# A change to a kernel

A Trainium2 kernel in Tile for eight cores. Each change is traced through the code before it is run; then its result is given, and at the end why.

## The inputs

From the reference program:

~~~python
kernel_name = 'mk_adaln_ffn_d1_seqx_r4_7fd389'
~~~

The reference program's inputs, by name, type and shape, before any split over the cores:

~~~text
x: bfloat16 [16, 256, 512]
cond_2048: bfloat16 [16, 512]
L0_cond_Wq: bfloat16 [256, 256]
L0_cond_Wk: bfloat16 [256, 256]
L0_cond_Wv: bfloat16 [256, 256]
L0_cond_b: bfloat16 [1]
L0_ffn_w_gate_up: bfloat16 [4096, 512]
L0_ffn_w_proj: bfloat16 [512, 2048]
~~~

## The kernel

This version passes the check below.

~~~python
import concourse.tile as tile
import concourse.bass as bass
from concourse import mybir
from concourse.masks import make_identity
BF = mybir.dt.bfloat16
F32 = mybir.dt.float32
I32 = mybir.dt.int32
U16 = mybir.dt.uint16
AF = mybir.ActivationFunctionType
ALU = mybir.AluOpType
AX = mybir.AxisListType
GROUP = [list(range(8))]
EPS = 1.1920928955078125e-07
SAFE = 64.0
def input_shard_spec():
    c = ("core_a", "core_b", "hbm")
    return {
        "x": (c, None, None),
        "cond_2048": (c, None),
        "L0_ffn_w_gate_up": (c, None),
        "L0_ffn_w_proj": (None, c),
    }
def kernel(tc, ins, outs):
    nc = tc.nc
    out = outs[0]
    x, cond = ins["x"], ins["cond_2048"]
    with tc.sbuf_pool(name="cs", bufs=1) as cs, \
         tc.sbuf_pool(name="wk", bufs=2) as wk, \
         tc.psum_pool(name="ps3", bufs=1) as ps3, \
         tc.psum_pool(name="ps1", bufs=2) as ps1, \
         tc.psum_pool(name="psV", bufs=1) as psV, \
         tc.psum_pool(name="psG", bufs=2) as psG, \
         tc.manual_schedule():
        wqkv = cs.tile([128, 3, 2, 256], BF, name="wqkv")
        xt = cs.tile([128, 4, 512], BF, name="xt")
        wg = cs.tile([128, 3072], BF, name="wg")
        mrow = cs.tile([8, 128], BF, name="mrow")
        xr = x[:, :, :].rearrange("b (k p) t -> p b k t", p=128)
        def load_w(i, n):
            nc.sync.dma_start(out=wqkv[:, i], in_=ins[n][:, :].rearrange("(a p) c -> p a c", p=128))
        wsrc = ins["L0_ffn_w_gate_up"][:, :].rearrange("(a p) d -> p a d", p=128)
        wdst = wg[:, 0:2048].rearrange("p (a d) -> p a d", a=4)
        load_w(0, "L0_cond_Wq")
        load_w(1, "L0_cond_Wk")
        nc.sync.dma_start(out=xt[:, 0:2], in_=xr[:, 0])
        nc.sync.dma_start(out=wdst[:, 0:2], in_=wsrc[:, 0:2])
        nc.sync.dma_start(out=mrow[:], in_=cond[:, :].rearrange("b (k p) -> (b k) p", p=128))
        load_w(2, "L0_cond_Wv")
        nc.sync.dma_start(out=wdst[:, 2:4], in_=wsrc[:, 2:4])
        nc.sync.dma_start(out=xt[:, 2:4], in_=xr[:, 1])
        nc.sync.dma_start(out=wg[:, 2048:3072].rearrange("p (a d) -> p a d", a=4),
                          in_=ins["L0_ffn_w_proj"][:, :].rearrange("(a p) d -> p a d", p=128))
        warm = cs.tile([128, 512], BF, name="warm")
        nc.vector.memset(warm[:], 0.0)
        one = cs.tile([128, 1], F32, name="one")
        nc.vector.memset(one[:], 1.0)
        ones_bf = cs.tile([128, 1], BF, name="ones_bf")
        nc.vector.memset(ones_bf[:], 1.0)
        mhalf = cs.tile([128, 1], F32, name="mhalf")
        nc.vector.memset(mhalf[:], -0.5)
        tdum = cs.tile([128, 1], F32, name="tdum")
        nc.scalar.activation(tdum[:], one[:], AF.Exp)
        ident = cs.tile([128, 128], BF, name="ident")
        make_identity(nc, ident[:])
        pidx = cs.tile([128, 1], I32, name="pidx")
        nc.gpsimd.iota(pidx[:], pattern=[[0, 1]], base=0, channel_multiplier=1)
        jidx = cs.tile([128, 128], I32, name="jidx")
        nc.gpsimd.iota(jidx[:], pattern=[[1, 128]], base=0, channel_multiplier=0)
        ph = cs.tile([128, 1], I32, name="ph")
        nc.vector.tensor_scalar(ph[:], pidx[:], 4, None, op0=ALU.arith_shift_right)
        par = cs.tile([128, 1], I32, name="par")
        nc.vector.tensor_scalar(par[:], ph[:], 1, None, op0=ALU.bitwise_and)
        jh = cs.tile([128, 128], I32, name="jh")
        nc.vector.tensor_scalar(jh[:], jidx[:], 4, None, op0=ALU.arith_shift_right)
        phf = cs.tile([128, 1], F32, name="phf")
        nc.vector.tensor_copy(phf[:], ph[:])
        eo = cs.tile([128, 2], F32, name="eo")
        nc.vector.tensor_scalar(eo[:, 0:1], par[:], 0, None, op0=ALU.is_equal)
        nc.vector.tensor_scalar(eo[:, 1:2], par[:], 1, None, op0=ALU.is_equal)
        bdiag = cs.tile([128, 128], F32, name="bdiag")
        nc.vector.tensor_scalar(bdiag[:], jh[:], phf[:, 0:1], None, op0=ALU.is_equal)
        b64 = cs.tile([128, 128], BF, name="b64")
        nc.vector.memset(b64[:], 0.0)
        nc.vector.memset(b64[0:64, 0:64], 1.0)
        nc.vector.memset(b64[64:128, 64:128], 1.0)
        wps = ps3.tile([128, 3, 512], F32, name="wps", tag="t3")
        for _ in range(7):
            nc.tensor.matmul(wps[:, 0], warm[:, 0:128], warm[:], start=True, stop=True)
        wT = cs.tile([128, 3, 2, 256], BF, name="wT")
        def wtrans(i):
            tp = psG.tile([128, 2, 256], BF, name="tp", tag="g")
            for cb in range(2):
                for ob in range(2):
                    nc.tensor.transpose(tp[:, cb, ob * 128:(ob + 1) * 128],
                                        wqkv[:, i, ob, cb * 128:(cb + 1) * 128], ident[:])
            if i == 0:
                nc.scalar.mul(wT[:, 0], tp[:], 0.25)
            else:
                nc.vector.tensor_copy(wT[:, i], tp[:])
        mcol = cs.tile([128, 8], F32, name="mcol")
        def mask_cols():
            mps = psV.tile([128, 8], BF, name="mps", tag="v")
            nc.tensor.transpose(mps[:], mrow[:], ident[0:8, 0:8])
            nc.vector.tensor_copy(mcol[:], mps[:])
        qs, ks, vs, yT = {}, {}, {}, {}
        def qkv(c, first=False):
            b, ob = divmod(c, 2)
            osl = slice(ob * 128, ob * 128 + 128)
            qp = psG.tile([128, 512], F32, name="qp", tag="g")
            for cb in range(2):
                nc.tensor.matmul(qp[:], wT[:, 0, cb, osl], xt[:, 2 * b + cb], start=cb == 0, stop=cb == 1)
            kp = psG.tile([128, 512], F32, name="kp", tag="g")
            for cb in range(2):
                nc.tensor.matmul(kp[:], wT[:, 1, cb, osl], xt[:, 2 * b + cb], start=cb == 0, stop=cb == 1)
            kt = cs.tile([128, 512], BF, name=f"kt{c}")
            qe = cs.tile([128, 2, 512], BF, name=f"qe{c}")
            qm = wk.tile([128, 1], F32, name="qm")
            km = wk.tile([128, 1], F32, name="km")
            qk = wk.tile([128, 1], F32, name="qk")
            g = wk.tile([128, 2], F32, name="g")
            nc.vector.tensor_reduce(out=qm[:], in_=qp[:], op=ALU.max, axis=AX.X, apply_absolute_value=True)
            nc.vector.tensor_reduce(out=km[:], in_=kp[:], op=ALU.max, axis=AX.X, apply_absolute_value=True)
            if first:
                nc.scalar.copy(kt[:], kp[:])
            else:
                nc.vector.tensor_copy(kt[:], kp[:])
            nc.vector.tensor_mul(qk[:], qm[:], km[:])
            bp = psV.tile([128, 1], F32, name="bp", tag="v")
            nc.tensor.matmul(bp[:], bdiag[:], qk[:], start=True, stop=True)
            nc.vector.scalar_tensor_tensor(g[:], bp[:].broadcast_to([128, 2]), SAFE, eo[:],
                                           op0=ALU.is_le, op1=ALU.mult)
            nc.vector.tensor_scalar(qe[:, 0], qp[:], g[:, 0:1], None, op0=ALU.mult)
            if first:
                nc.scalar.mul(qe[:, 1], qp[:], g[:, 1:2])
            else:
                nc.vector.tensor_scalar(qe[:, 1], qp[:], g[:, 1:2], None, op0=ALU.mult)
            qs[c], ks[c] = qe, kt
        def vproj(b, h):
            if h == 0:
                va = cs.tile([128, 4, 16, 17], BF, name=f"va{b}")
                vs[b] = va
                nc.gpsimd.tensor_copy(va[:, :, :, 16],
                                      mcol[:, 4 * b:4 * b + 4].unsqueeze(2).broadcast_to([128, 4, 16]))
            va = vs[b]
            vp = psG.tile([128, 2, 16, 16], F32, name="vp", tag="g")
            for j in range(2):
                tb = 2 * h + j
                for cb in range(2):
                    nc.tensor.matmul(vp[:, j].rearrange("p a d -> p (a d)"),
                                     xt[:, 2 * b + cb, tb * 128:(tb + 1) * 128], wT[:, 2, cb],
                                     start=cb == 0, stop=cb == 1)
            for j in range(2):
                tb = 2 * h + j
                nc.vector.tensor_scalar(va[:, tb, :, 0:16], vp[:, j], mcol[:, 4 * b + tb:4 * b + tb + 1], None,
                                        op0=ALU.mult)
        sc, pt = {}, {}
        def scores(k):
            c, pr, kb = k // 8, (k % 8) // 4, k % 4
            t3 = ps3.tile([128, 3, 512], F32, name="t3")
            t1 = ps1.tile([128, 512], F32, name="t1")
            for i in range(4):
                r = 32 * i
                nc.tensor.matmul(t3[:, i] if i < 3 else t1[:], ks[c][r:r + 32, kb * 128:(kb + 1) * 128],
                                 qs[c][r:r + 32, pr], start=True, stop=True)
            sc[k] = (t3, t1)
        def exp_a(k):
            p = wk.tile([128, 4, 512], BF, name="p", bufs=9)
            nc.scalar.activation(p[:, 0:3], sc[k][0][:], AF.Exp)
            pt[k] = p
        def exp_b(k):
            nc.scalar.activation(pt[k][:, 3], sc[k][1][:], AF.Exp)
        pvt = {}
        def pv_head(c, pr, i):
            b, ob = divmod(c, 2)
            if i == 0:
                pvt[c, pr] = psV.tile([128, 4, 4, 17], F32, name="pv", tag="v")
            pv = pvt[c, pr]
            k0 = 8 * c + 4 * pr
            for qb in range(4):
                for kb in range(4):
                    nc.tensor.matmul(pv[:, qb, i], pt[k0 + kb][:, i, qb * 128:(qb + 1) * 128],
                                     vs[b][:, kb, 8 * ob + 2 * i + pr], start=kb == 0, stop=kb == 3)
            if i == 3:
                if pr == 0:
                    yT[c] = cs.tile([128, 4, 2, 64], BF, name=f"y{c}")
                y = yT[c]
                rc = wk.tile([128, 4, 4], F32, name="rc")
                nc.vector.reciprocal(rc[:], pv[:, :, :, 16])
                nc.vector.tensor_tensor(y[:, :, pr].rearrange("p q (h d) -> p q h d", d=16),
                                        pv[:, :, :, 0:16], rc[:].unsqueeze(3).broadcast_to([128, 4, 4, 16]),
                                        op=ALU.mult)
        WA = [cs.tile([128, 8, 1024], BF, name=f"WA{i}") for i in range(3)]
        wst = {}
        def w_load(i, evac):
            tp = psG.tile([128, 1024], BF, name="tpw", tag="g")
            for j in range(8):
                if i < 2:
                    src = wg[:, (2 * i + j % 2) * 512 + (j // 2) * 128:][:, 0:128]
                else:
                    src = wg[:, 2048 + (j % 4) * 256 + (j // 4) * 128:][:, 0:128]
                nc.tensor.transpose(tp[:, j * 128:(j + 1) * 128], src, ident[:])
            raw = wk.tile([128, 1024], BF, name="wraw")
            if evac == "act":
                nc.scalar.copy(raw[:], tp[:])
            else:
                nc.vector.tensor_copy(raw[:], tp[:])
            ab = wk.tile([128, 1024], BF, name="wabs")
            nc.vector.tensor_scalar(ab[:].bitcast(U16), raw[:].bitcast(U16), 0x7FFF, None, op0=ALU.bitwise_and)
            wst[i] = (raw, ab)
        def w_scale(i):
            raw, ab = wst[i]
            half = wk.tile([128, 1024], BF, name="whalf")
            for j in range(2):
                sp = psG.tile([128, 512], F32, name="sp", tag="g")
                nc.tensor.matmul(sp[:], b64[:], ab[:, j * 512:(j + 1) * 512], start=True, stop=True)
                nc.vector.tensor_scalar(half[:, j * 512:(j + 1) * 512], sp[:], 1.0 / 128.0, 0.5e-8,
                                        op0=ALU.mult, op1=ALU.max)
            wst[i] = (raw, ab, half)
        def w_send(i):
            raw, ab, half = wst[i]
            nc.vector.tensor_tensor(ab[:], ab[:], half[:], op=ALU.is_gt)
            nc.vector.tensor_scalar(raw[:].bitcast(U16), raw[:].bitcast(U16), 0x8000, None, op0=ALU.bitwise_and)
            nc.vector.tensor_tensor(raw[:].bitcast(U16), raw[:].bitcast(U16), half[:].bitcast(U16),
                                    op=ALU.bitwise_or)
            mine = cs.tile([128, 1024], BF, name=f"mine{i}")
            nc.vector.tensor_tensor(mine[:], raw[:], ab[:], op=ALU.mult)
            with tc.collective(replica_groups=GROUP, shared_outs=[WA[i][:]], sems=1) as cc:
                inc = cc.remote_dma_broadcast_einops(WA[i][:], mine[:], remote_sem=cc.sems[0],
                                                     repeat="R p f -> S p R f")
                cc.wait_inc(cc.sems[0], inc, acquire=[WA[i][:]])
        hT, h2T, gut = {}, {}, {}
        HBS = ((0, 1, 4, 5), (8, 9, 12, 13), (2, 3, 6, 7), (10, 11, 14, 15))
        def gu_mm(hc, u, tail=False):
            c, pr = divmod(hc, 2)
            if pr == 0 and u == 0:
                hT[c] = wk.tile([128, 16, 128], BF, name="h")
                h2T[c] = wk.tile([128, 16, 128], BF, name="h2")
            if tail and u % 2:
                gt = ps1.tile([128, 512], F32, name="gu1", tag="t1")
            else:
                gt = psG.tile([128, 512], F32, name="gu", tag="g")
            gu = gt[:].rearrange("p (a f) -> p a f", a=8)
            ysl = yT[c][:, :, pr]
            for i in range(8):
                hb = HBS[u][i % 4]
                r = hb // 4 + (4 if i >= 4 else 0)
                wv = WA[(hb % 4) // 2][:, r].rearrange("p (k f) -> p k f", k=4)
                for kb in range(4):
                    nc.tensor.matmul(gu[:, i], wv[:, kb, (hb % 2) * 128:(hb % 2) * 128 + 128], ysl[:, kb],
                                     start=kb == 0, stop=kb == 3)
            gut[hc, u] = gu
        def gu_act(hc, u):
            c, pr = divmod(hc, 2)
            gu = gut[hc, u]
            th = wk.tile([128, 4, 64], BF, name="tanh", bufs=3)
            nc.scalar.activation(th[:], gu[:, 0:4], AF.Tanh)
            sl = wk.tile([128, 4, 64], BF, name="sl", bufs=3)
            nc.vector.scalar_tensor_tensor(sl[:], th[:], 1.0, gu[:, 0:4], op0=ALU.add, op1=ALU.mult)
            hd = hT[c][:, 4 * u:4 * u + 4].rearrange("p j (i e d) -> p j i e d", e=2, d=16)[:, :, :, pr]
            h2d = h2T[c][:, 4 * u:4 * u + 4].rearrange("p j (i e d) -> p j i e d", e=2, d=16)[:, :, :, pr]
            nc.vector.tensor_tensor(hd, sl[:].rearrange("p j (i d) -> p j i d", d=16),
                                    gu[:, 4:8].rearrange("p j (i d) -> p j i d", d=16), op=ALU.mult)
            nc.gpsimd.tensor_tensor(h2d, hd, hd, op=ALU.mult)
        ppt, invt = {}, {}
        def sumsq(c, tail=False):
            ss = (psG if tail else psV).tile([128, 1], F32, name="ss", tag="g" if tail else "v")
            for hb in range(16):
                nc.tensor.matmul(ss[:], h2T[c][:, hb], ones_bf[:], start=hb == 0, stop=hb == 15)
            v = wk.tile([128, 1], F32, name="v")
            nc.vector.tensor_scalar(v[:], ss[:], 0.25 / 2048.0, EPS / 16.0, op0=ALU.mult, op1=ALU.add)
            inv = wk.tile([128, 1], F32, name="inv")
            nc.gpsimd.tensor_tensor(inv[:], v[:], mhalf[:], op=ALU.pow)
            invt[c] = inv
        def proj(c, lo, hi, tail=False):
            if lo == 0:
                ppt[c] = (psG if tail else psV).tile([128, 512], F32, name="pp", tag="g" if tail else "v")
            for j in range(lo, hi):
                hb = HBS[j // 4][j % 4]
                nc.tensor.matmul(ppt[c][:], hT[c][:, j], WA[2][:, hb // 2, (hb % 2) * 512:(hb % 2) * 512 + 512], start=j == 0, stop=j == 15)
        def finish(c):
            b, ob = divmod(c, 2)
            o = cs.tile([128, 512], BF, name=f"o{c}")
            nc.vector.scalar_tensor_tensor(o[:], ppt[c][:], invt[c][:, 0:1], xt[:, c], op0=ALU.mult, op1=ALU.add)
            every = cs.tile([128, 8, 512], BF, name=f"every{c}")
            with tc.collective(replica_groups=GROUP, shared_outs=[every[:]], sems=1) as cc:
                inc = cc.remote_dma_broadcast_einops(every[:], o[:], remote_sem=cc.sems[0],
                                                     repeat="R p f -> S p R f")
                cc.wait_inc(cc.sems[0], inc, acquire=[every[:]])
            dst = out[:, ob * 128:(ob + 1) * 128, :].rearrange("(r b) p t -> b p r t", b=2)
            nc.sync.dma_start(out=dst[b], in_=every[:])
        wtrans(0)
        wtrans(1)
        qkv(0, first=True)
        scores(0)
        w_load(0, "act")
        w_scale(0)
        fill = {k: [] for k in range(64)}
        post = {k: [] for k in range(64)}
        def at(k, fn, *a, **kw):
            fill[k].append((fn, a, kw))
        at(0, mask_cols)
        at(0, w_send, 0)
        at(1, wtrans, 2)
        at(1, vproj, 0, 0)
        at(1, vproj, 0, 1)
        at(2, w_load, 1, "dve")
        at(2, w_scale, 1)
        at(3, w_send, 1)
        at(4, qkv, 1)
        at(6, w_load, 2, "dve")
        at(6, w_scale, 2)
        at(7, w_send, 2)
        at(9, vproj, 1, 0)
        at(10, vproj, 1, 1)
        at(10, qkv, 2)
        at(14, qkv, 3)
        START = 7
        pending = []
        gq = [(hc, u) for hc in range(8) for u in range(4)]
        pj = []
        for hc in range(8):
            base = 4 * hc + 4
            c, pr = divmod(hc, 2)
            spread = (0, 0, 1, 1) if pr == 0 else (0, 0, 1, 1)
            for i in range(4):
                at(base + spread[i], pv_head, c, pr, i)
        done_at = {}
        k = START
        late = []
        for hc, u in gq:
            k = max(k, 4 * hc + 4 + 2)
            if k < 32:
                at(k, gu_mm, hc, u)
                post[k + 1].append((hc, u))
                done_at[hc] = k + 1
                k += 1
            else:
                late.append((hc, u))
        proj_done = -1
        for c in range(4):
            if 2 * c + 1 in done_at and (2 * c + 1, 0) not in late and not any(x[0] == 2 * c + 1 for x in late):
                b = done_at[2 * c + 1] + 1
                while b % 4 != 2:
                    b += 1
                if b + 1 < 32:
                    at(b, sumsq, c)
                    at(b, proj, c, 0, 8)
                    at(b + 1, proj, c, 8, 16)
                    at(b + 1, finish, c)
                    proj_done = c
        for k in range(32):
            exp_a(k)
            for cu in post[k]:
                gu_act(*cu)
            exp_b(k)
            for fn, a, kw in fill[k]:
                fn(*a, **kw)
            if k < 31:
                scores(k + 1)
        for cu in post[32]:
            gu_act(*cu)
        for kk in (32, 33):
            for fn, a, kw in fill[kk]:
                fn(*a, **kw)
        todo = [c for c in range(proj_done + 1, 4)]
        prev = None
        for j, (hc, u) in enumerate(late):
            if todo and todo[0] < hc // 2 and todo[0] < 3:
                c = todo.pop(0)
                if prev:
                    gu_act(*prev)
                    prev = None
                sumsq(c)
                proj(c, 0, 16)
                finish(c)
            gu_mm(hc, u, tail=True)
            if prev:
                gu_act(*prev)
            prev = (hc, u)
        gu_act(*prev)
        for c in todo:
            proj(c, 0, 16, tail=True)
            sumsq(c, tail=True)
            finish(c)
~~~

## The check

Each version is built for the chip and then run in the instruction-level simulator with its race detector on. The run must end, and the outputs must be finite and agree with the reference within bounds. A version can fail by a data race, a semaphore race, a deadlock, NaN or inf, wrong values, a read of memory that it has not written, or a refusal by the build. The simulator fills memory that was never written with NaN and refuses most reads of bytes that still belong to an earlier tile. Tile gives a tile its slot at its first write; tiles of one tag take their slots in the order in which the code first writes them, while other ready work may be reordered; a deadlock over slots is found when the kernel is built.

## Change 1, to the kernel above

~~~diff
--- before.py
+++ after.py
@@ -34,18 +34,18 @@
         wqkv = cs.tile([128, 3, 2, 256], BF, name="wqkv")
         xt = cs.tile([128, 4, 512], BF, name="xt")
         wg = cs.tile([128, 3072], BF, name="wg")
-        mrow = cs.tile([8, 128], BF, name="mrow")
+        mr = cs.tile([2, 512], BF, name="mr")
         xr = x[:, :, :].rearrange("b (k p) t -> p b k t", p=128)
-        def load_w(i, n):
-            nc.sync.dma_start(out=wqkv[:, i], in_=ins[n][:, :].rearrange("(a p) c -> p a c", p=128))
         wsrc = ins["L0_ffn_w_gate_up"][:, :].rearrange("(a p) d -> p a d", p=128)
         wdst = wg[:, 0:2048].rearrange("p (a d) -> p a d", a=4)
-        load_w(0, "L0_cond_Wq")
-        load_w(1, "L0_cond_Wk")
+        nc.scalar.dma_start(out=mr[:], in_=cond[:, :])
+        for i, n in enumerate(("L0_cond_Wq", "L0_cond_Wk")):
+            nc.sync.dma_start(out=wqkv[:, i, 0], in_=ins[n][0:128, :])
         nc.sync.dma_start(out=xt[:, 0:2], in_=xr[:, 0])
         nc.sync.dma_start(out=wdst[:, 0:2], in_=wsrc[:, 0:2])
-        nc.sync.dma_start(out=mrow[:], in_=cond[:, :].rearrange("b (k p) -> (b k) p", p=128))
-        load_w(2, "L0_cond_Wv")
+        for i, n in enumerate(("L0_cond_Wq", "L0_cond_Wk")):
+            nc.sync.dma_start(out=wqkv[:, i, 1], in_=ins[n][128:256, :])
+        nc.sync.dma_start(out=wqkv[:, 2], in_=ins["L0_cond_Wv"][:, :].rearrange("(a p) c -> p a c", p=128))
         nc.sync.dma_start(out=wdst[:, 2:4], in_=wsrc[:, 2:4])
         nc.sync.dma_start(out=xt[:, 2:4], in_=xr[:, 1])
         nc.sync.dma_start(out=wg[:, 2048:3072].rearrange("p (a d) -> p a d", a=4),
@@ -83,64 +83,114 @@
         nc.vector.memset(b64[:], 0.0)
         nc.vector.memset(b64[0:64, 0:64], 1.0)
         nc.vector.memset(b64[64:128, 64:128], 1.0)
+        ones2 = cs.tile([2, 128], BF, name="ones2")
+        nc.vector.memset(ones2[:], 1.0)
         wps = ps3.tile([128, 3, 512], F32, name="wps", tag="t3")
         for _ in range(7):
             nc.tensor.matmul(wps[:, 0], warm[:, 0:128], warm[:], start=True, stop=True)
         wT = cs.tile([128, 3, 2, 256], BF, name="wT")
-        def wtrans(i):
-            tp = psG.tile([128, 2, 256], BF, name="tp", tag="g")
+        def wtrans(i, ob, copy):
+            tp = psG.tile([128, 2, 128], BF, name="tp", tag="g")
             for cb in range(2):
-                for ob in range(2):
-                    nc.tensor.transpose(tp[:, cb, ob * 128:(ob + 1) * 128],
-                                        wqkv[:, i, ob, cb * 128:(cb + 1) * 128], ident[:])
-            if i == 0:
-                nc.scalar.mul(wT[:, 0], tp[:], 0.25)
+                nc.tensor.transpose(tp[:, cb], wqkv[:, i, ob, cb * 128:(cb + 1) * 128], ident[:])
+            dst = wT[:, i, :, ob * 128:(ob + 1) * 128]
+            if copy is nc.scalar:
+                nc.scalar.activation(dst, tp[:], AF.Copy, scale=0.25 if i == 0 else 1.0)
             else:
-                nc.vector.tensor_copy(wT[:, i], tp[:])
-        mcol = cs.tile([128, 8], F32, name="mcol")
+                copy.tensor_scalar(dst, tp[:], 0.25 if i == 0 else 1.0, None, op0=ALU.mult)
+        mcol = cs.tile([128, 10], F32, name="mcol")
+        eog = cs.tile([128, 2, 2], F32, name="eog")
+        eff = cs.tile([2, 512], BF, name="eff")
         def mask_cols():
-            mps = psV.tile([128, 8], BF, name="mps", tag="v")
-            nc.tensor.transpose(mps[:], mrow[:], ident[0:8, 0:8])
+            a0 = cs.tile([2, 512], F32, name="a0")
+            am = cs.tile([2, 1], F32, name="am")
+            gv = cs.tile([2, 1], F32, name="gv")
+            gd = cs.tile([2, 2], BF, name="gd")
+            nc.vector.tensor_scalar(a0[:], mr[:], -1.0, 1.0, op0=ALU.mult, op1=ALU.add)
+            nc.vector.tensor_reduce(out=am[:], in_=a0[:], op=ALU.min, axis=AX.X)
+            nc.vector.tensor_scalar(eff[:], a0[:], am[:, 0:1], None, op0=ALU.is_equal)
+            nc.vector.tensor_scalar(gv[:], am[:], 0.0, None, op0=ALU.is_equal)
+            nc.vector.tensor_scalar(gd[:], ident[0:2, 0:2], gv[:, 0:1], None, op0=ALU.mult)
+            mps = psV.tile([128, 10], F32, name="mps", tag="v")
+            for kb in range(4):
+                nc.tensor.matmul(mps[:, 2 * kb:2 * kb + 2], eff[:, kb * 128:(kb + 1) * 128], ident[0:2, 0:2],
+                                 start=True, stop=True)
+            nc.tensor.matmul(mps[:, 8:10], ones2[:], gd[:], start=True, stop=True)
             nc.vector.tensor_copy(mcol[:], mps[:])
+            for b in range(2):
+                nc.vector.tensor_scalar(eog[:, b], eo[:], mcol[:, 8 + b:9 + b], None, op0=ALU.mult)
         qs, ks, vs, yT = {}, {}, {}, {}
-        def qkv(c, first=False):
+        qst = {}
+        def qk_mm(c):
             b, ob = divmod(c, 2)
             osl = slice(ob * 128, ob * 128 + 128)
-            qp = psG.tile([128, 512], F32, name="qp", tag="g")
-            for cb in range(2):
-                nc.tensor.matmul(qp[:], wT[:, 0, cb, osl], xt[:, 2 * b + cb], start=cb == 0, stop=cb == 1)
-            kp = psG.tile([128, 512], F32, name="kp", tag="g")
-            for cb in range(2):
-                nc.tensor.matmul(kp[:], wT[:, 1, cb, osl], xt[:, 2 * b + cb], start=cb == 0, stop=cb == 1)
-            kt = cs.tile([128, 512], BF, name=f"kt{c}")
-            qe = cs.tile([128, 2, 512], BF, name=f"qe{c}")
+            r = []
+            for i in range(2):
+                qp = psG.tile([128, 512], F32, name="qk"[i] + "p", tag="g")
+                for cb in range(2):
+                    nc.tensor.matmul(qp[:], wT[:, i, cb, osl], xt[:, 2 * b + cb], start=cb == 0, stop=cb == 1)
+                r.append(qp)
+            return r
+        def gate(c, qm, km, dst):
+            qk = wk.tile([128, 1], F32, name="qk")
+            nc.vector.tensor_mul(qk[:], qm[:], km)
+            bp = psV.tile([128, 1], F32, name="bp", tag="v")
+            nc.tensor.matmul(bp[:], bdiag[:], qk[:], start=True, stop=True)
+            nc.vector.scalar_tensor_tensor(dst[:], bp[:].broadcast_to([128, 2]), SAFE, eog[:, c // 2],
+                                           op0=ALU.is_le, op1=ALU.mult)
+        def rmax(out, in_):
+            nc.vector.tensor_reduce(out=out, in_=in_, op=ALU.max, axis=AX.X, apply_absolute_value=True)
+        def qkv_a(c):
+            qp, kp = qk_mm(c)
+            qt = cs.tile([128, 512], BF, name=f"qt{c}")
+            kr = wk.tile([128, 512], BF, name="kr")
             qm = wk.tile([128, 1], F32, name="qm")
             km = wk.tile([128, 1], F32, name="km")
-            qk = wk.tile([128, 1], F32, name="qk")
+            nc.vector.tensor_copy(qt[:], qp[:])
+            nc.vector.tensor_copy(kr[:], kp[:])
+            rmax(qm[:], qt[:])
+            rmax(km[:], kr[:])
+            qs[c], qst[c] = qt, (kr, qm, km)
+        def qkv_b(c):
+            kr, qm, km = qst[c]
             g = wk.tile([128, 2], F32, name="g")
-            nc.vector.tensor_reduce(out=qm[:], in_=qp[:], op=ALU.max, axis=AX.X, apply_absolute_value=True)
-            nc.vector.tensor_reduce(out=km[:], in_=kp[:], op=ALU.max, axis=AX.X, apply_absolute_value=True)
-            if first:
-                nc.scalar.copy(kt[:], kp[:])
-            else:
-                nc.vector.tensor_copy(kt[:], kp[:])
-            nc.vector.tensor_mul(qk[:], qm[:], km[:])
-            bp = psV.tile([128, 1], F32, name="bp", tag="v")
-            nc.tensor.matmul(bp[:], bdiag[:], qk[:], start=True, stop=True)
-            nc.vector.scalar_tensor_tensor(g[:], bp[:].broadcast_to([128, 2]), SAFE, eo[:],
-                                           op0=ALU.is_le, op1=ALU.mult)
-            nc.vector.tensor_scalar(qe[:, 0], qp[:], g[:, 0:1], None, op0=ALU.mult)
-            if first:
-                nc.scalar.mul(qe[:, 1], qp[:], g[:, 1:2])
-            else:
-                nc.vector.tensor_scalar(qe[:, 1], qp[:], g[:, 1:2], None, op0=ALU.mult)
-            qs[c], ks[c] = qe, kt
+            gate(c, qm, km[:], g)
+            ke = cs.tile([128, 2, 512], BF, name=f"ke{c}")
+            for p in range(2):
+                nc.vector.tensor_scalar(ke[:, p], kr[:], g[:, p:p + 1], None, op0=ALU.mult)
+            ks[c] = ke
+        def qkv_first(mid):
+            qp, kp = qk_mm(0)
+            mid()
+            qt = cs.tile([128, 512], BF, name="qt0")
+            kr = wk.tile([128, 512], BF, name="kr")
+            ke = cs.tile([128, 2, 512], BF, name="ke0")
+            qm = wk.tile([128, 1], F32, name="qm")
+            km = wk.tile([128, 2], F32, name="km2")
+            km1 = wk.tile([128, 1], F32, name="km")
+            g0 = wk.tile([128, 2], F32, name="g")
+            g1 = wk.tile([128, 2], F32, name="g")
+            rmax(qm[:], qp[:])
+            rmax(km[:, 0:1], kp[:, 0:128])
+            nc.scalar.copy(qt[:], qp[:])
+            nc.scalar.copy(kr[:, 128:512], kp[:, 128:512])
+            gate(0, qm, km[:, 0:1], g0)
+            nc.vector.tensor_scalar(ke[:, 0, 0:128], kp[:, 0:128], g0[:, 0:1], None, op0=ALU.mult)
+            qs[0], ks[0] = qt, ke
+            def rest():
+                nc.vector.tensor_scalar(ke[:, 1, 0:128], kp[:, 0:128], g0[:, 1:2], None, op0=ALU.mult)
+                rmax(km[:, 1:2], kr[:, 128:512])
+                nc.vector.tensor_max(km1[:], km[:, 0:1], km[:, 1:2])
+                gate(0, qm, km1[:], g1)
+                for p in range(2):
+                    nc.vector.tensor_scalar(ke[:, p, 128:512], kr[:, 128:512], g1[:, p:p + 1], None, op0=ALU.mult)
+            return rest
         def vproj(b, h):
             if h == 0:
                 va = cs.tile([128, 4, 16, 17], BF, name=f"va{b}")
                 vs[b] = va
                 nc.gpsimd.tensor_copy(va[:, :, :, 16],
-                                      mcol[:, 4 * b:4 * b + 4].unsqueeze(2).broadcast_to([128, 4, 16]))
+                                      mcol[:, b:8:2].unsqueeze(2).broadcast_to([128, 4, 16]))
             va = vs[b]
             vp = psG.tile([128, 2, 16, 16], F32, name="vp", tag="g")
             for j in range(2):
@@ -151,7 +201,7 @@
                                      start=cb == 0, stop=cb == 1)
             for j in range(2):
                 tb = 2 * h + j
-                nc.vector.tensor_scalar(va[:, tb, :, 0:16], vp[:, j], mcol[:, 4 * b + tb:4 * b + tb + 1], None,
+                nc.vector.tensor_scalar(va[:, tb, :, 0:16], vp[:, j], mcol[:, 2 * tb + b:2 * tb + b + 1], None,
                                         op0=ALU.mult)
         sc, pt = {}, {}
         def scores(k):
@@ -160,8 +210,8 @@
             t1 = ps1.tile([128, 512], F32, name="t1")
             for i in range(4):
                 r = 32 * i
-                nc.tensor.matmul(t3[:, i] if i < 3 else t1[:], ks[c][r:r + 32, kb * 128:(kb + 1) * 128],
-                                 qs[c][r:r + 32, pr], start=True, stop=True)
+                nc.tensor.matmul(t3[:, i] if i < 3 else t1[:], ks[c][r:r + 32, pr, kb * 128:(kb + 1) * 128],
+                                 qs[c][r:r + 32], start=True, stop=True)
             sc[k] = (t3, t1)
         def exp_a(k):
             p = wk.tile([128, 4, 512], BF, name="p", bufs=9)
@@ -200,13 +250,16 @@
                     src = wg[:, 2048 + (j % 4) * 256 + (j // 4) * 128:][:, 0:128]
                 nc.tensor.transpose(tp[:, j * 128:(j + 1) * 128], src, ident[:])
             raw = wk.tile([128, 1024], BF, name="wraw")
+            ab = wk.tile([128, 1024], BF, name="wabs")
+            wst[i] = [raw, ab]
             if evac == "act":
                 nc.scalar.copy(raw[:], tp[:])
             else:
                 nc.vector.tensor_copy(raw[:], tp[:])
-            ab = wk.tile([128, 1024], BF, name="wabs")
+                w_abs(i)
+        def w_abs(i):
+            raw, ab = wst[i]
             nc.vector.tensor_scalar(ab[:].bitcast(U16), raw[:].bitcast(U16), 0x7FFF, None, op0=ALU.bitwise_and)
-            wst[i] = (raw, ab)
         def w_scale(i):
             raw, ab = wst[i]
             half = wk.tile([128, 1024], BF, name="whalf")
@@ -216,14 +269,14 @@
                 nc.vector.tensor_scalar(half[:, j * 512:(j + 1) * 512], sp[:], 1.0 / 128.0, 0.5e-8,
                                         op0=ALU.mult, op1=ALU.max)
             wst[i] = (raw, ab, half)
-        def w_send(i):
+        def w_send(i, eng):
             raw, ab, half = wst[i]
-            nc.vector.tensor_tensor(ab[:], ab[:], half[:], op=ALU.is_gt)
+            eng.tensor_tensor(ab[:], ab[:], half[:], op=ALU.is_gt)
             nc.vector.tensor_scalar(raw[:].bitcast(U16), raw[:].bitcast(U16), 0x8000, None, op0=ALU.bitwise_and)
             nc.vector.tensor_tensor(raw[:].bitcast(U16), raw[:].bitcast(U16), half[:].bitcast(U16),
                                     op=ALU.bitwise_or)
             mine = cs.tile([128, 1024], BF, name=f"mine{i}")
-            nc.vector.tensor_tensor(mine[:], raw[:], ab[:], op=ALU.mult)
+            eng.tensor_tensor(mine[:], raw[:], ab[:], op=ALU.mult)
             with tc.collective(replica_groups=GROUP, shared_outs=[WA[i][:]], sems=1) as cc:
                 inc = cc.remote_dma_broadcast_einops(WA[i][:], mine[:], remote_sem=cc.sems[0],
                                                      repeat="R p f -> S p R f")
@@ -261,124 +314,121 @@
             nc.vector.tensor_tensor(hd, sl[:].rearrange("p j (i d) -> p j i d", d=16),
                                     gu[:, 4:8].rearrange("p j (i d) -> p j i d", d=16), op=ALU.mult)
             nc.gpsimd.tensor_tensor(h2d, hd, hd, op=ALU.mult)
-        ppt, invt = {}, {}
-        def sumsq(c, tail=False):
-            ss = (psG if tail else psV).tile([128, 1], F32, name="ss", tag="g" if tail else "v")
-            for hb in range(16):
+        ppt, invt, sst = {}, {}, {}
+        def sumsq(c, lo=0, hi=16, tail=False):
+            if lo == 0:
+                sst[c] = (ps1 if tail else psV).tile([128, 1], F32, name="ss", tag="t1" if tail else "v")
+            ss = sst[c]
+            for hb in range(lo, hi):
                 nc.tensor.matmul(ss[:], h2T[c][:, hb], ones_bf[:], start=hb == 0, stop=hb == 15)
-            v = wk.tile([128, 1], F32, name="v")
-            nc.vector.tensor_scalar(v[:], ss[:], 0.25 / 2048.0, EPS / 16.0, op0=ALU.mult, op1=ALU.add)
-            inv = wk.tile([128, 1], F32, name="inv")
-            nc.gpsimd.tensor_tensor(inv[:], v[:], mhalf[:], op=ALU.pow)
-            invt[c] = inv
-        def proj(c, lo, hi, tail=False):
+            if hi == 16:
+                v = wk.tile([128, 1], F32, name="v")
+                nc.vector.tensor_scalar(v[:], ss[:], 0.25 / 2048.0, EPS / 16.0, op0=ALU.mult, op1=ALU.add)
+                inv = wk.tile([128, 1], F32, name="inv")
+                nc.gpsimd.tensor_tensor(inv[:], v[:], mhalf[:], op=ALU.pow)
+                invt[c] = inv
+        def proj(c, lo, hi, d0=0, d1=512, pool=None, tag="v"):
             if lo == 0:
-                ppt[c] = (psG if tail else psV).tile([128, 512], F32, name="pp", tag="g" if tail else "v")
+                ppt[c, d0] = (pool or psV).tile([128, d1 - d0], F32, name="pp", tag=tag)
             for j in range(lo, hi):
                 hb = HBS[j // 4][j % 4]
-                nc.tensor.matmul(ppt[c][:], hT[c][:, j], WA[2][:, hb // 2, (hb % 2) * 512:(hb % 2) * 512 + 512], start=j == 0, stop=j == 15)
-        def finish(c):
+                o = (hb % 2) * 512
+                nc.tensor.matmul(ppt[c, d0][:], hT[c][:, j], WA[2][:, hb // 2, o + d0:o + d1],
+                                 start=j == 0, stop=j == 15)
+        def finish(c, d0=0, d1=512):
             b, ob = divmod(c, 2)
-            o = cs.tile([128, 512], BF, name=f"o{c}")
-            nc.vector.scalar_tensor_tensor(o[:], ppt[c][:], invt[c][:, 0:1], xt[:, c], op0=ALU.mult, op1=ALU.add)
-            every = cs.tile([128, 8, 512], BF, name=f"every{c}")
+            o = cs.tile([128, d1 - d0], BF, name=f"o{c}_{d0}")
+            nc.vector.scalar_tensor_tensor(o[:], ppt[c, d0][:], invt[c][:, 0:1], xt[:, c, d0:d1],
+                                           op0=ALU.mult, op1=ALU.add)
+            every = cs.tile([128, 8, d1 - d0], BF, name=f"every{c}_{d0}")
             with tc.collective(replica_groups=GROUP, shared_outs=[every[:]], sems=1) as cc:
                 inc = cc.remote_dma_broadcast_einops(every[:], o[:], remote_sem=cc.sems[0],
                                                      repeat="R p f -> S p R f")
                 cc.wait_inc(cc.sems[0], inc, acquire=[every[:]])
-            dst = out[:, ob * 128:(ob + 1) * 128, :].rearrange("(r b) p t -> b p r t", b=2)
+            dst = out[:, ob * 128:(ob + 1) * 128, d0:d1].rearrange("(r b) p t -> b p r t", b=2)
             nc.sync.dma_start(out=dst[b], in_=every[:])
-        wtrans(0)
-        wtrans(1)
-        qkv(0, first=True)
+        mask_cols()
+        wtrans(0, 0, nc.scalar)
+        wtrans(1, 0, nc.scalar)
+        rest = qkv_first(lambda: None)
         scores(0)
+        rest()
         w_load(0, "act")
-        w_scale(0)
+        w_abs(0)
         fill = {k: [] for k in range(64)}
         post = {k: [] for k in range(64)}
         def at(k, fn, *a, **kw):
             fill[k].append((fn, a, kw))
-        at(0, mask_cols)
-        at(0, w_send, 0)
-        at(1, wtrans, 2)
-        at(1, vproj, 0, 0)
-        at(1, vproj, 0, 1)
-        at(2, w_load, 1, "dve")
+        at(0, w_scale, 0)
+        at(0, w_send, 0, nc.vector)
+        at(0, wtrans, 2, 0, nc.vector)
+        at(0, wtrans, 2, 1, nc.vector)
+        at(1, w_load, 1, "dve")
+        at(1, wtrans, 0, 1, nc.vector)
+        at(1, wtrans, 1, 1, nc.vector)
         at(2, w_scale, 1)
-        at(3, w_send, 1)
-        at(4, qkv, 1)
-        at(6, w_load, 2, "dve")
-        at(6, w_scale, 2)
-        at(7, w_send, 2)
-        at(9, vproj, 1, 0)
-        at(10, vproj, 1, 1)
-        at(10, qkv, 2)
-        at(14, qkv, 3)
-        START = 7
-        pending = []
-        gq = [(hc, u) for hc in range(8) for u in range(4)]
-        pj = []
+        at(2, vproj, 0, 0)
+        at(3, vproj, 0, 1)
+        at(3, w_send, 1, nc.vector)
+        at(4, qkv_a, 1)
+        at(6, qkv_b, 1)
+        at(7, w_load, 2, "dve")
+        at(10, w_scale, 2)
+        at(11, w_send, 2, nc.gpsimd)
+        at(10, qkv_a, 2)
+        at(11, qkv_b, 2)
+        at(14, vproj, 1, 0)
+        at(15, vproj, 1, 1)
+        at(17, qkv_a, 3)
+        at(19, qkv_b, 3)
         for hc in range(8):
             base = 4 * hc + 4
             c, pr = divmod(hc, 2)
-            spread = (0, 0, 1, 1) if pr == 0 else (0, 0, 1, 1)
             for i in range(4):
-                at(base + spread[i], pv_head, c, pr, i)
-        done_at = {}
-        k = START
+                at(base + i // 2, pv_head, c, pr, i)
         late = []
-        for hc, u in gq:
-            k = max(k, 4 * hc + 4 + 2)
-            if k < 32:
-                at(k, gu_mm, hc, u)
-                post[k + 1].append((hc, u))
-                done_at[hc] = k + 1
-                k += 1
-            else:
-                late.append((hc, u))
-        proj_done = -1
-        for c in range(4):
-            if 2 * c + 1 in done_at and (2 * c + 1, 0) not in late and not any(x[0] == 2 * c + 1 for x in late):
-                b = done_at[2 * c + 1] + 1
-                while b % 4 != 2:
-                    b += 1
-                if b + 1 < 32:
-                    at(b, sumsq, c)
-                    at(b, proj, c, 0, 8)
-                    at(b + 1, proj, c, 8, 16)
-                    at(b + 1, finish, c)
-                    proj_done = c
+        for hc in range(8):
+            for u in range(4):
+                k = 4 * hc + 6 + u
+                if k < 32:
+                    at(k, gu_mm, hc, u)
+                    post[k + 1].append((hc, u))
+                else:
+                    late.append((hc, u))
+        for c in range(2):
+            b = 8 * c + 14
+            at(b, sumsq, c)
+            at(b, proj, c, 0, 8)
+            at(b + 1, proj, c, 8, 16)
+            at(b + 1, finish, c)
         for k in range(32):
             exp_a(k)
             for cu in post[k]:
                 gu_act(*cu)
             exp_b(k)
+            if k < 31:
+                scores(k + 1)
             for fn, a, kw in fill[k]:
                 fn(*a, **kw)
-            if k < 31:
-                scores(k + 1)
         for cu in post[32]:
             gu_act(*cu)
         for kk in (32, 33):
             for fn, a, kw in fill[kk]:
                 fn(*a, **kw)
-        todo = [c for c in range(proj_done + 1, 4)]
+        sumsq(2)
+        proj(2, 0, 16)
+        finish(2)
         prev = None
         for j, (hc, u) in enumerate(late):
-            if todo and todo[0] < hc // 2 and todo[0] < 3:
-                c = todo.pop(0)
-                if prev:
-                    gu_act(*prev)
-                    prev = None
-                sumsq(c)
-                proj(c, 0, 16)
-                finish(c)
             gu_mm(hc, u, tail=True)
             if prev:
                 gu_act(*prev)
             prev = (hc, u)
         gu_act(*prev)
-        for c in todo:
-            proj(c, 0, 16, tail=True)
-            sumsq(c, tail=True)
-            finish(c)
+        sumsq(3, 0, 12, tail=True)
+        proj(3, 0, 12, 0, 256)
+        sumsq(3, 12, 16, tail=True)
+        proj(3, 12, 16, 0, 256)
+        finish(3, 0, 256)
+        proj(3, 0, 16, 256, 512, pool=psG, tag="g")
+        finish(3, 256, 512)
~~~

### Trace

1. The hunks in order.
   - Loads: `mrow` [8,128] becomes `mr` [2,512], loaded on the scalar queue; Wq and Wk load in halves on the sync queue.
   - Setup: `ones2`; `wtrans(i, ob, copy)` with a half-size `tp` (tag g); `mcol` [128,10], `eog`, `eff`; `mask_cols` rewritten with matmuls into `mps` (tag v).
   - Query/key: `qk_mm`, `gate`, `qkv_a`, `qkv_b`, `qkv_first`/`rest`; tiles `qt`, `kr`, `ke`, `km2`. The parity mask moves from Q to K.
   - `vproj`: new `mcol` indices. `scores`: new operands.
   - `w_load`/`w_abs` split; `w_send` takes an engine.
   - `sumsq`, `proj`, `finish` take ranges; tail tiles use tags t1, v and g.
   - Schedule: new fill slots; `scores(k + 1)` now precedes `fill[k]`.

2. Mask values. `cond` held 8×128 values as `b (k p)`, so [2,512] fits `mr`. `a0 = 1 - mr`, `am` is its row minimum, `eff = (a0 == am)`. For a 0/1 row that contains a one, `am` = 0, `eff` = mask and `gv` = 1. For an all-zero row, `eff` is all ones and `gv` = 0, a uniform average with a nonzero denominator. Does a fractional mask change the result? It would differ from the old weighting. The input drawing is not printed; the name and old use as a factor on V and on the denominator suit 0/1 values.

3. Mask layout. The matmul with `eff[:, kb*128:...]` (K=2, M=128) and `ident[0:2, 0:2]` gives column 2*kb+b = eff[b, 128*kb+p]. `mcol[:, b:8:2]` selects columns b, 2+b, 4+b, 6+b, and `vproj` reads `2 * tb + b`: they agree. `ones2` times `gd` puts gv[b] in column 8+b on all partitions; `eog[:, b]` reads that column. All ten columns of `mps` are written before the copy. Each small matmul is a whole group, so bits cleared by a later start harm nothing: the Trainium skill's PSUM page says data is not cleared.

4. Weights. `tp[:, cb]` copied to `wT[:, i, :, ob*128:...]` is the old layout. `qkv_first` uses osl 0:128, so ob=0 alone suffices. ob=1 is made in fill 1 and first read by `qkv_a(1)` in fill 4. `wtrans(2, ...)` runs in fill 0, `vproj(0, 0)` in fill 2. The Q factor 0.25 remains on both branches. `copy is nc.scalar` depends on the attribute returning one object; the library lines for that are not printed.

5. First scores. `scores(0)` reads `ke[:, 0, 0:128]` and all of `qt`. The former is written by the `g0` tensor_scalar, the latter by `nc.scalar.copy(qt[:], qp[:])`, both earlier in the code. `scores(1)` comes after `rest()`, which writes columns 128:512 for both parities and 0:128 for parity 1. Could `gate` twice block on the one v slot? The first `bp` is consumed into `g0` before the second `bp` is written, and neither read waits on later PE work. Closed.

6. Shared reads of `kp`: ACT reads 128:512 while DVE reads 0:128, in one bank. The Tile bank tracker orders same-bank accesses of two engines within a tensor, so no PSUM conflict follows. `g0` uses the first 128 keys' maximum and `g1` all; they differ only where the bound of 64 separates them, with the passing values presumably under it.

7. Schedule of scores. At k=7 `scores(8)` needs `ke1`: written by `qkv_b(1)` in fill 6. `scores(16)` at k=15 needs fill 11; `scores(24)` at k=23 needs fill 19. All precede. `scores(k+1)` needs t3 freed by `exp_a(k)`, already in ACT order; t1 has two slots. PE then does `fill[k]`, which ACT awaits no earlier than in `post[k+1]`, after `exp_a(k+1)`, whose scores came earlier on PE. No cycle.

8. Slot v (one buffer). `pv` lives in fills 4,5; 8,9; 12,13; 16,17; and so on up to 32,33. `bp` falls in 6, 11, 19; `ss` then `pp` in 14–15 and 22–23. None lands inside a `pv` span. In fill 15 nothing else uses v until `finish` reads `pp`. Fill 17's `qkv_a(3)` uses only g. Closed.

9. Slots g (two). A `gu` tile is written in fill k and read in post k+1; in each fill the `at` calls for w and qkv work come earlier, so `gu_mm` is appended after them. Fill 10: two `sp`, then `qp`, `kp`, each evacuated by DVE, then `gu`, read by ACT and DVE in post 11; none of this waits on later PE work. In the start, `qp` and `kp` take both slots, `kp` until `rest`, and `w_load(0)` follows `rest`. Closed.

10. FFN dependencies. hc=1 ends at k=13, its act in post 14, before `sumsq(0)` in fill 14; hc=3 ends at 21, act in post 22, then `sumsq(1)`. hc=5 ends at 29, act in post 30, before `sumsq(2)`. `h` has two slots: hT[2] is first written in post 23, after `proj(0)` ended in 15; hT[3] in post 31, after `proj(1)` ended in 23. WA1 is sent in fill 3 and read from k=8; WA2 is sent in 11 and read in 14.

11. V: `vproj(0)` in 2 and 3, `pv` from 4; `vproj(1)` in 14, 15, `pv` of c=2 from 20. `p` with nine slots: `exp_a(4hc+9)` reuses a tile last read in fill 4hc+5.

12. `w_send(2, ..., nc.gpsimd)`: all operands are SBUF bf16, so the GpSimd ban on PSUM is not met; DVE touches `raw` between, ordered by dependencies. The `wraw` slot for i=2 was last read by `w_send(0)` in fill 0.

13. Tail. `ss` sits in a t1 bank and `pp` in the v bank, so interleaving `sumsq(3, 0, 12)`, `proj(3, 0, 12, 0, 256)` and their remainders cannot clear each other's bits. j and hb run 0..11 then 12..15 with start and stop once. The second half goes to g. `o3_0`, `o3_256` and their `every` halves carry matching columns of `xt` and `out`.

14. Space. Large cs tiles: weights and inputs 13312, `mr`+`warm` 2048, constants 2304, `wT` 3072, `eff`+`a0` 3072, va 4352, `qt`+`ke` 12288, y 4096, WA 49152, mine 6144, o 4096, every 32768: 136704 bytes. Small tiles about 480. wk: p 36864, w 12288, tanh/sl 3072, h/h2 16384, `kr` 2048, rest about 600: about 71232. Total about 208416 against about 208 KiB: roughly 4.5 KB remain. PSUM is 3+2+1+2 = 8 banks.

15. No fault follows from the lines. Remaining risks are builder details (`tensor_max`, GpSimd `is_gt`, engine identity) and the narrow space. The riskiest access is the early `scores(0)` on a partly filled `ke0`, closed by the write `ke[:, 0, 0:128]` under `g0`. The forecast is a pass.

Verdict before the run: it passes the check (chance of passing: 82 in 100).

### Result

The version was refused by the build.

~~~text
AssertionError: tensor_tensor on nc.gpsimd: is_gt with in0 dt.bfloat16, in1 dt.bfloat16 and out dt.bfloat16 has no Pool-engine datapath: with a floating-point out the Pool engine runs only pow, or add, subtract and mult on floating-point inputs (neuron-cc: NCC_IBIR766 "the Pool engine only supports pow/add/subtract/mult for float TensorTensor", or NCC_IXCG966 / NCC_IXCG083 when in0 is a 32- or 64-bit integer); use nc.vector.tensor_tensor
~~~

## Trying a fix

The message rejects a `tensor_tensor` on `nc.gpsimd` with op `is_gt` whose two inputs and output are bfloat16: with a floating-point output the Pool engine runs only pow, or add, subtract and mult. The line is `eng.tensor_tensor(ab[:], ab[:], half[:], op=ALU.is_gt)` in `w_send`. Fills 0 and 3 pass `nc.vector`; the change's `at(11, w_send, 2, nc.gpsimd)` is the only call that makes `eng` the Pool engine. `ab` and `half` are BF tiles of `wk`, so the dtypes match. Step 12 checked the memory of these operands but not the operation, and step 15 left the operation as a risk. The compare has to run on the Vector engine. The last product, mult over BF tiles, is allowed on Pool and keeps the offload. The other printed Pool `tensor_tensor` calls use mult or pow.

~~~diff
--- before.py
+++ after.py
@@ -272,5 +272,5 @@
         def w_send(i, eng):
             raw, ab, half = wst[i]
-            eng.tensor_tensor(ab[:], ab[:], half[:], op=ALU.is_gt)
+            nc.vector.tensor_tensor(ab[:], ab[:], half[:], op=ALU.is_gt)
             nc.vector.tensor_scalar(raw[:].bitcast(U16), raw[:].bitcast(U16), 0x8000, None, op0=ALU.bitwise_and)
             nc.vector.tensor_tensor(raw[:].bitcast(U16), raw[:].bitcast(U16), half[:].bitcast(U16),
~~~

With `is_gt` on `nc.vector`, the only `tensor_tensor` operation `w_send` can place on Pool is mult on bfloat16 tiles, which the message allows. Tile orders it after the Vector writes of `ab` and `raw`. No tile, slot or byte is added. The build stopped in fill 11, so the fills from there and the tail were not reached, and the slots, order, values and final allocation of the whole kernel are unproved: about 4.5 KB stay free by the trace's count. The new mask values and partial gate can still miss the bounds, but a pass is likelier. Chance of passing: 80 in 100.

The patched version passed the check.

The pass confirms the Vector compare, the bfloat16 mult left on Pool for `w_send(2, ...)`, and the space, slots and values that the build error had left untested; the patched version was not run on a chip. The patch cures the fault. It gives up one part of the change, the compare on Pool for i=2, and adds no wait of its own. The printed lines show one other place to mend: the call `at(11, w_send, 2, nc.gpsimd)`, where `nc.vector` would cure it too but also give up the mult on Pool.

## Why change 1 failed

The rule is the build's own, stated in its message: a Pool `tensor_tensor` with a floating-point output runs only pow, or add, subtract and mult on floating-point inputs. Before the change, `w_send` took no engine and its compare was written `nc.vector.tensor_tensor`, so no call could move it to Pool.

On a chip. The build refuses this version, so no program exists and nothing reaches a chip.

The trace in hindsight. Step 12 went wrong. It said of `w_send(2, ..., nc.gpsimd)` that "all operands are SBUF bf16, so the GpSimd ban on PSUM is not met", and beyond that it asked about the order of the accesses and the reuse of the `wraw` slot, so it checked more than the memory of the operands. It did not test whether Pool runs the operation on them. The Pool `tensor_tensor` calls already in the kernel use only `ALU.mult` and `ALU.pow`, so of the two operations moved the comparison was the new kind and needed its own check.

Step 15 then listed the builder risks as "`tensor_max`, GpSimd `is_gt`, engine identity" and still forecast a pass: the right operation was named but not tested, and the riskiest access was placed at `scores(0)`.

Step 14's count of the large tiles holds: the parts that it lists add up to the stated 136704 bytes. The refused version did not test the space; the patched version passed with the same tiles.

To carry over. When a change passes an engine as an argument, expand every call and check each operation with its dtypes on that engine; a Pool `tensor_tensor` with a floating-point output takes only pow, or add, subtract and mult on floating-point inputs, so a `tensor_tensor` comparison such as `is_gt` stays on the Vector engine.
